# A change to a kernel

A Trainium2 kernel in raw Bass. Each change is traced through the code before it is run; then its result is given, and at the end why.

## The inputs

The reference program's inputs, by name, type and shape:

~~~text
x: float32 [4, 256, 256]
fside_BxSxS_0: float32 [4, 256, 256]
cond_512: float32 [4, 64]
L0_cond_w: float32 [256]
L0_cond_u: float32 [256]
L0_attn_W: float32 [256, 256]
L0_attn_g1: float32 [16]
L0_attn_g2: float32 [16]
L0_attn_g3: float32 [16]
L0_cond2_w: float32 [256]
L0_cond2_u: float32 [256]
L0_ffn_weight: bfloat16 [256, 256]
L0_ffn_bias: bfloat16 [256]
L1_cond_w: float32 [256]
L1_cond_u: float32 [256]
L1_attn_w_q: float32 [256, 256]
L1_attn_w_k: float32 [256, 256]
L1_attn_w_v: float32 [256, 256]
L1_attn_w_o: float32 [256, 256]
L1_cond2_w: float32 [256]
L1_cond2_u: float32 [256]
L1_ffn_w1: float32 [1024, 256]
L1_ffn_w2: float32 [256, 1024]
~~~

## The kernel

This version passes the check below. Parts that the changes do not touch are left out, as marked.

~~~python
from contextlib import ExitStack
import numpy as np
import concourse.bass as bass
from concourse import mybir
ALU = mybir.AluOpType
ACT = mybir.ActivationFunctionType
AX = mybir.AxisListType.X
F32 = mybir.dt.float32
BF16 = mybir.dt.bfloat16
F16 = mybir.dt.float16
UP = 1024.0
FP8 = mybir.dt.float8e4
P = 128
B, T, C = 4, 256, 256
HALF = C // P
TT = T // P
SEG = HALF * T
N = B * SEG
H, D = 16, 16
SLOT = 32
CH = 4
PAIRS = H // 2
LAYERS = 4
HID = 4 * C
EXP30 = float(np.exp(np.float32(30.0)))
# ... lines 26 to 29 left out
BLOCKED = -1e30
QSCALE = float(D) ** -0.5
# ... lines 32 to 43 stand in the diff
    "qkproj_done", "vproj_done", "v_ones", "rope_done", "qkp_done", "padq_done", "v1_done", "qtr_done", "qTb_done", "ktr_done",
    "kT1_done", "kTb_done", "mx_mm_done", "negmax_done", "qre_done", "qT1_done", "s1_done", "e1_done",
    "pv1_done", "rows1_done", "turned1_done", "y1_done", "ytr1_done", "yT1_done", "out1_done",
# ... lines 47 to 50 left out
def build(nc, xT_d, kT_d, vec_d, cond_d, gains_d, gcol_d, attn0_d, ffn0_d, bias0_d, attn1_d, w1_d, w2_d,
          ident_d, rope_d, out_d):
    ctx = ExitStack()
    with ctx:
        def sb(name, shape, dt=F32):
            return ctx.enter_context(nc.sbuf_tensor(name, shape, dt))
        S = {n: ctx.enter_context(nc.semaphore(n)) for n in LOADS + STEPS}
# ... lines 58 to 66 stand in the diff
        mid = sb("mid", [P, RING, 2, SEG])
        fwd = sb("fwd", [P, RING, 2, SEG])
        bwd = sb("bwd", [P, RING, 2, SEG])
# ... lines 70 to 74 left out
        fb = sb("fb", [P, B])
        dtf = sb("dtf", [P, B])
        ew = sb("ew", [P, LAYERS, HALF])
        dw = sb("dw", [P, LAYERS, HALF])
        dec = sb("dec", [P, LAYERS, B, HALF])
# ... lines 80 to 92 stand in the diff
        w8 = sb("w8", [P, HALF, C], BF16)
        w8q = sb("w8q", [P, HALF, C], FP8)
        bias8 = sb("bias8", [P, HALF], BF16)
        rope = sb("rope", [P, TT, 2, D])
        kp = sb("kp", [P, 2, 2 * TT * H, SLOT])
# ... lines 98 to 106 stand in the diff
        sq = kp[:, 0, TT * H:TT * H + TT * H // 2, :].rearrange("p a b -> p (a b)")
        ss = sb("ss", [P, TT * H])
        rs = sb("rs", [P, TT * H])
# ... lines 110 to 123 left out
        rot1 = [G[1][:, i * SEG:(i + 1) * SEG].rearrange("p (h d) -> p h d", d=D) for i in range(2)]
        rot2 = [G[1][:, (2 + i) * SEG:(3 + i) * SEG].rearrange("p (h d) -> p h d", d=D) for i in range(2)]
        w1a = G[0][:, :].rearrange("p (h n c) -> p h n c", h=HALF, n=4)
# ... lines 127 to 134 stand in the diff
        xrnd = [fwd[:, 0, i, :].rearrange("p (u c) -> p u c", u=TT) for i in range(2)]
        xqb = [mid[:, 0, i, 0:SEG // 2].bitcast(BF16).rearrange("p (u c) -> p u c", u=TT) for i in range(2)]
        xqT = [bwd[:, 0, i // 2, (i % 2) * SEG // 2:(i % 2 + 1) * SEG // 2].bitcast(BF16)
# ... lines 138 to 144 left out
        hqT = [kT[:, HID + i * HID // 2:HID + (i + 1) * HID // 2].bitcast(BF16) for i in range(2)]
        PS = ctx.enter_context(nc.psum_tensor("PS", [P, 4, 512], F32))
        PM = ctx.enter_context(nc.psum_tensor("PM", [P, 2, 512], F32))
# ... lines 148 to 157 stand in the diff
        def steps1(p, lag):
            return [n for at, n in WKV1.items() if at + lag == p]
# ... lines 160 to 163 left out
        def vt_col(buf, row):
            return vt[:, buf, row, :]
# ... lines 166 to 171 stand in the diff
        AT_K = (-13, -9, 3, 11)
        TILES = B * TT
# ... lines 174 to 192 left out
        def due(slots, p):
            return [i for i, at in enumerate(slots) if at == p]
# ... lines 195 to 198 left out
        def _(sp):
# ... lines 200 to 215 left out
            sp.wait_ge(S["scan_done"], 4 * LAYERS * B)
            sp.wait_ge(S["m_done"], LAYERS * B)
            sp.dma_start(w1f, w1_d).then_inc(S["ld_w1"], 16)
            sp.dma_start(w2f, w2_d).then_inc(S["ld_w2"], 16)
# ... lines 220 to 225 left out
        def _(pool):
            count = [0]
            def link(ins):
                count[0] += 1
                ins.then_inc(S["pool_chain"], 1)
                pool.wait_ge(S["pool_chain"], count[0])
            def wkv(n):
                l, b, r = wkv_at(n)
                pool.wait_ge(S["mv_done"], n + 1)
                pool.wait_ge(S["scan_done"], 4 * n + 2)
                nc.gpsimd.dma_start(fwd[:, r], mid[:, r], accum_op=ALU.add).then_inc(S[f"mid_added{r}"], 16)
# ... lines 237 to 253 stand in the diff
            pool.wait_ge(S["decay_exp"], 2)
            for l in range(LAYERS):
                nc.gpsimd.tensor_tensor(dec[:, l], dw[:, l, None, :].broadcast_to([P, B, HALF]),
                                        dtf[:, :, None].broadcast_to([P, B, HALF]),
                                        ALU.mult).then_inc(S["decay_ready"], 1)
# ... lines 259 to 277 stand in the diff
            for u in range(TT):
                at = D + 1 + u
                link(nc.gpsimd.memset(kp[half[1], :, TT * H + u * H:TT * H + (u + 1) * H, at:at + 1], BLOCKED))
                link(nc.gpsimd.memset(kp[half[0], :, u * H:(u + 1) * H, at:at + 1], 1.0))
            for b in range(2):
                nc.gpsimd.memset(kp[:, b, kq, D:D + 1], 0.0).then_inc(S["padq_done"], 1)
            wkv(10)
            for p in SLOTS1:
                if p + 3 in AT_QK[2:]:
                    b = AT_QK.index(p + 3)
                    pool.wait_ge(S["qre_done"], b - 1)
                    nc.gpsimd.memset(kp[:, b % 2, kq, D:D + 1], 0.0).then_inc(S["padq_done"], 1)
# ... lines 290 to 292 left out
        def _(act):
            nc.scalar.preload_act_table_set("exp_and_others")
            def tanh(s, b):
                if s == 0:
                    act.wait_ge(S[f"ld_x{b}"], 16)
                else:
                    act.wait_ge(S["x_done"], B * (s - 1) + b + 1)
                if s == 1:
                    act.wait_ge(S["proj0_done"], b + 1)
# ... lines 302 to 305 left out
                nc.scalar.activation(sg[:, seg(b)], xT[:, seg(b)], ACT.Tanh, scale=0.5).then_inc(S["tanh_done"], 1)
            def prepare(n):
                l, b, r = wkv_at(n)
                if RING <= n < RING + EARLY:
                    act.wait_ge(S["den_early"], n - RING + 1)
                elif n >= RING + EARLY:
                    act.wait_ge(S[f"mid_added{r}"], added(n - RING))
                for h in range(HALF):
                    nc.scalar.activation(mid[:, r, 0, h * T:(h + 1) * T], kT[:, seg(b, h * T, T)], ACT.Exp,
                                         bias=vec[:, 1, l, h:h + 1]).then_inc(S["prep_done"], 1)
                if n == 0:
                    act.wait_ge(S["decay_ready"], 1 + LAYERS)
                if n >= 2:
                    act.wait_ge(S["scan_done"], 4 * (n - 1))
                nc.scalar.activation(DT[n % 2][:, 0:SEG].rearrange("p (h t) -> p h t", t=T)[:, :, 1:T],
                                     dec[:, l, b, :, None].broadcast_to([P, HALF, T - 1]),
                                     ACT.Copy).then_inc(S["prep_done"], 1)
            def wkv(n):
                l, b, r = wkv_at(n)
                if n < EARLY:
                    act.wait_ge(S["den_early"], n + 1)
                else:
                    act.wait_ge(S[f"back_added{r}"], added(n))
                nc.scalar.activation(fwd[:, r, 0], fwd[:, r, 0], ACT.Ln, bias=lnmin[:]).then_inc(S["ln_done"], 1)
                act.wait_ge(S["ln_done"], n + 1)
# ... lines 331 to 337 stand in the diff
                    act.wait_ge(S["decay_exp"], 1)
                    nc.scalar.activation(dw[:], ew[:], ACT.Exp, scale=-1.0).then_inc(S["decay_exp"], 1)
                    act.wait_ge(S["cond_sum"], 1)
                    nc.scalar.activation(cth[:], csum[:], ACT.Tanh, scale=0.5).then_inc(S["cond_tanh"], 1)
                    act.wait_ge(S["decay_edge"], 2)
# ... lines 343 to 345 left out
                tanh(0, b)
            nc.scalar.preload_act_table_set("natural_log_exp_and_others")
# ... lines 348 to 359 stand in the diff
                act.wait_ge(S["pads_set"], 3)
                nc.scalar.activation(rs[:], ss[:], ACT.Ln, scale=1.0 / D, bias=epsc[:]).then_inc(S["rs0_done"], 1)
                act.wait_ge(S["rs0_done"], 2 * b + 1)
                nc.scalar.activation(rs[:], rs[:], ACT.Exp, scale=-0.5).then_inc(S["rs0_done"], 1)
            def kT_copy(b):
                act.wait_ge(S["ktr0_done"], b + 1)
                if b >= 2:
                    act.wait_ge(S["qk0_done"], PAIRS * (b - 1))
# ... lines 368 to 390 stand in the diff
                    prepare(n)
                if p < B * PAIRS:
                    act.wait_ge(S["qk0_done"], p + 1)
                    if p >= 4:
                        act.wait_ge(S["pv0_done"], (p - 4) // 2 + 1)
                    if p % 2 == 0:
                        nc.scalar.activation(E[:, p % 4], PS[:, 2 * (p % 2):2 * (p % 2) + 2, :], ACT.Exp,
                                             bias=negc[:], scale=escale[:]).then_inc(S["e0_done"], 1)
                    else:
                        q = p // 2
                        if q >= 2:
                            act.wait_ge(S["vcols_done"], q - 1)
                        for i in range(2):
# ... lines 404 to 418 stand in the diff
            tanh(1, B - 1)
            for b in range(B):
                act.wait_ge(S["ffn0_done"], b + 1)
                nc.scalar.activation(y8[:, b], PS[:, b, :], ACT.Copy, scale=sc8[:, 5:6]).then_inc(S["y8_done"], 1)
# ... lines 423 to 449 left out
            for p in SLOTS1:
# ... lines 451 to 467 left out
                if 0 <= p < B * PAIRS:
                    if p >= 4:
                        act.wait_ge(S["pv1_done"], (p - 4) // 2 + 1)
                    for i in range(2):
                        act.wait_ge(S["s1_done"], 2 * p + i + 1)
                        nc.scalar.activation(E[:, p % 4, i, 0:384], PS[:, i, 0:384], ACT.Exp,
                                             scale=QSCALE).then_inc(S["e1_done"], 1)
# ... lines 475 to 482 stand in the diff
                    nc.scalar.activation(vt[:, bb % 3, :, 0:D], PM[:, 0, :].rearrange("p (h d) -> p h d", d=D),
                                         ACT.Copy).then_inc(S["v1_done"], 1)
                for bb in due(AT_Q, p):
# ... lines 486 to 488 left out
                    nc.scalar.activation(qTb[bb % 2], PM[:].rearrange("p k (c t) -> p (k c) t", t=T),
                                         ACT.Copy).then_inc(S["qTb_done"], 1)
                for bb in due(AT_K, p):
# ... lines 492 to 496 left out
                    nc.scalar.activation(kTb[bb % 2], PM[:].rearrange("p k (c t) -> p (k c) t", t=T),
                                         ACT.Copy).then_inc(S["kTb_done"], 1)
                    nc.scalar.activation(kT1[bb % 3][:], PM[:].rearrange("p k (c t) -> p (k c) t", t=T),
                                         ACT.Copy).then_inc(S["kT1_done"], 1)
                if j == 5 and 0 <= b + 1 < B:
# ... lines 502 to 505 left out
                    nc.scalar.activation(qT1[bb % 2][:, :, :], PM[:].rearrange("p k (c t) -> p (k c) t", t=T),
                                         ACT.Copy).then_inc(S["qT1_done"], 1)
# ... lines 508 to 510 left out
        def _(dve):
            count = [0]
            def link(ins):
                count[0] += 1
                ins.then_inc(S["dve_chain"], 1)
                dve.wait_ge(S["dve_chain"], count[0])
            def gate(n):
                l, b, r = wkv_at(n)
                dve.wait_ge(S["rec_done"], n + 1)
                if n < EARLY:
                    dve.wait_ge(S["num_early"], n + 1)
                nc.vector.scalar_tensor_tensor(G[l][:, seg(b)], fwd[:, r, 0], 1e8, fwd[:, r, 1], ALU.min,
                                               ALU.mult).then_inc(S["gate_ready"], 1)
            def inputs(n):
# ... lines 525 to 554 stand in the diff
                link(nc.vector.tensor_tensor(fwd[:, r, i], fwd[:, r, i], bwd[:, r, i], ALU.add))
                dve.wait_ge(S["mv_done"], n + 1)
# ... lines 557 to 563 stand in the diff
                for n in steps(p, 2):
                    for i in range(2):
                        behind(n, i)
            def gated(s, b):
                dve.wait_ge(S["tanh_done"], B * s + b + 1)
# ... lines 569 to 588 stand in the diff
                nc.vector.scalar_tensor_tensor(khl[b % 2], khigh[b % 2], gcol[:, 2:3], rows, ALU.mult,
                                               ALU.add).then_inc(S["qT0_done"], 1)
                nc.vector.scalar_tensor_tensor(qlow[b % 2], rows, gq[:], qhigh[b % 2], ALU.mult,
                                               ALU.subtract).then_inc(S["qT0_done"], 1)
            def residual(done, n, s, b):
                dve.wait_ge(S[done], n)
                nc.vector.tensor_tensor(xT[:, seg(b)], PM[:, 1, :], xT[:, seg(b)], ALU.add).then_inc(S["x_done"], 1)
            dve.wait_ge(S["ld_cond"], 16)
            nc.vector.tensor_reduce(csum[:], cond[:], AX, ALU.add).then_inc(S["cond_sum"], 1)
# ... lines 598 to 608 left out
            dve.wait_ge(S["cond_sum"], 1)
            link(nc.vector.tensor_tensor(gg, gains[:, 0], gains[:, 1], ALU.mult))
            link(nc.vector.tensor_reduce(gmax[:], gg, AX, ALU.max, apply_absolute_value=True))
            link(nc.vector.tensor_scalar(gmax[:], gmax[:], 1e-30, None, ALU.max))
            nc.vector.tensor_scalar(negc[:], gmax[:], -(D ** 0.5), None, ALU.mult)
# ... lines 614 to 634 stand in the diff
                b, c = divmod(q, CH)
                dve.wait_ge(S["sums_done"], q + 1)
# ... lines 637 to 660 stand in the diff
                link(nc.vector.tensor_reduce(pm[:, b:b + 1], sg[:, seg(b)], AX, ALU.max, apply_absolute_value=True))
            def weight8():
# ... lines 663 to 665 left out
                link(nc.vector.reciprocal(sc8[:, 6:7], sc8[:, 2:3]))
                nc.vector.tensor_scalar(w8q[:], w8[:], sc8[:, 6:7], None, ALU.mult,
# ... lines 668 to 675 stand in the diff
                    gated_max(p - B * PAIRS - 5)
                if 1 <= p <= B * PAIRS and (p - 1) % 2 == 0:
# ... lines 678 to 694 stand in the diff
                    link(nc.vector.tensor_copy(identb[:], ident[:]))
# ... lines 696 to 704 left out
            for b in range(B):
                nc.vector.tensor_scalar(xq8[:, seg(b)], sg[:, seg(b)], sc8[:, 7:8], None,
                                        ALU.mult, saturate=False).then_inc(S["xq8_done"], 1)
            for b in range(B):
# ... lines 709 to 712 left out
                nc.vector.tensor_tensor(xT[:, seg(b)], xT[:, seg(b)], y8[:, b], ALU.add).then_inc(S["x_done"], 1)
                if 1 <= b <= 2:
                    gated(2, b - 1)
            def rotary(b, u):
# ... lines 717 to 722 left out
                rows, hd = 2 * H, D // 2
# ... lines 724 to 726 left out
                nc.vector.tensor_tensor(rot2[u][:, :, hd:D], ps[:, :, 0:hd],
                                        rope[:, u, 1, None, hd:D].broadcast_to([P, rows, hd]),
                                        ALU.mult).then_inc(S["rope_done"], 1)
                dve.wait_ge(S["rope_done"], TT * b + u + 1)
                dve.wait_ge(S["padq_done"], b + 1)
                for n in range(2):
                    nc.vector.tensor_tensor(kp[:, b % 2, (n * TT + u) * H:(n * TT + u + 1) * H, 0:D],
                                            rot1[u][:, n * H:(n + 1) * H, :], rot2[u][:, n * H:(n + 1) * H, :],
                                            ALU.add).then_inc(S["qkp_done"], 1)
# ... lines 736 to 744 left out
            def heads_out(q):
# ... lines 746 to 758 stand in the diff
                dve.wait_ge(S["ld_w2"], 16)
                nc.vector.tensor_reduce(wsc[:, 1:2], w2f, AX, ALU.add,
                                        apply_absolute_value=True).then_inc(S["wabs_done"], 1)
            def weight_scale():
# ... lines 763 to 765 left out
                nc.vector.reciprocal(wsc[:, 4:6], wsc[:, 2:4]).then_inc(S["wscale_done"], 1)
# ... lines 767 to 871 left out
        def _(pe):
            def project0(b):
                pe.wait_ge(S["a_done"], b + 1)
                if b == 0:
                    pe.wait_ge(S["ld_attn0"], 16)
                else:
                    pe.wait_ge(S["qT0_done"], 2 * b)
                for u in range(TT):
                    for k in range(HALF):
                        ins = nc.tensor.matmul(PM[:, 0, u * C:(u + 1) * C], sg[:, seg(b, k * T + u * P, P)],
                                               w0[:, 0, k, :], start=(k == 0), stop=(k == HALF - 1))
                ins.then_inc(S["proj0_done"], 1)
            def turn(b, first, done, wait):
                for s, n in wait:
                    pe.wait_ge(S[s], n)
                for c in range(CH):
                    for u in range(TT):
                        src = kp[:, b % 2, first + u * H + 4 * c:first + u * H + 4 * c + 4, :]
                        at = (c % 2) * T + u * P
                        ins = nc.tensor.transpose(PM[:, c // 2, at:at + P], src.rearrange("p g s -> p (g s)"), ident[:])
                ins.then_inc(S[done], 1)
            def scores0(p):
                b, j = divmod(p, PAIRS)
                c = j // 2
                if j == 0:
                    pe.wait_ge(S["qT0_done"], 2 * b + 2)
                if p >= 2:
                    pe.wait_ge(S["e0_done"], exps(p - 1))
                for u in range(TT):
                    for i in range(2):
                        r = SLOT * (2 * (j % 2) + i)
                        for n, q in enumerate((qhigh, qlow)):
                            ins = nc.tensor.matmul(PS[:, 2 * (p % 2) + i, u * T:(u + 1) * T],
                                                   khl[b % 2][r:r + SLOT, c, u * P:(u + 1) * P],
                                                   q[b % 2][r:r + SLOT, c, :], start=(n == 0), stop=(n == 1))
                ins.then_inc(S["qk0_done"], 1)
# ... lines 908 to 918 stand in the diff
            def turn_rows(q, ready, done):
# ... lines 920 to 923 left out
                ins.then_inc(S[done], 1)
            def turn_y(b, done, wait):
                for s, n in wait:
                    pe.wait_ge(S[s], n)
                for h in range(HALF):
                    for u in range(TT):
                        ins = nc.tensor.transpose(PM[:, 1, h * T + u * P:h * T + (u + 1) * P],
                                                  ytok[:, u, h * P:(h + 1) * P], ident[:])
                ins.then_inc(S[done], 1)
            def project_out(w, ready, n, done):
                pe.wait_ge(S[ready], n)
                for o in range(HALF):
                    for k in range(HALF):
                        ins = nc.tensor.matmul(PM[:, 1, o * T:(o + 1) * T], w[:, k, o * P:(o + 1) * P], yT[:, k, :],
                                               start=(k == 0), stop=(k == HALF - 1))
                ins.then_inc(S[done], 1)
# ... lines 940 to 945 left out
            for p in range(SLOTS0):
                b, j = divmod(p, PAIRS)
# ... lines 948 to 964 stand in the diff
                    nc.tensor.matmul(PM[:, 0, 0:P], sc8[:, 0:1].broadcast_to([P, P]), ident[:],
# ... lines 966 to 1058 left out
            def token_rows(b):
# ... lines 1060 to 1066 left out
                for n, tile in enumerate((sg, xT)):
                    for u in range(TT):
                        for k in range(HALF):
                            at = u * C + k * P
                            ins = nc.tensor.transpose(PM[:, n, at:at + P], tile[:, seg(b, k * T + u * P, P)], ident[:])
                ins.then_inc(S["tok_done"], 1)
            def turn_x(b):
                pe.wait_ge(S["xqb_done"], b + 1)
                for u in range(TT):
                    for k in range(HALF):
                        at = (u * HALF + k) * P
# ... lines 1078 to 1174 left out
def kernel(x, fside_BxSxS_0, cond_512, L0_cond_w, L0_cond_u, L0_attn_W, L0_attn_g1, L0_attn_g2, L0_attn_g3,
           L0_cond2_w, L0_cond2_u, L0_ffn_weight, L0_ffn_bias, L1_cond_w, L1_cond_u, L1_attn_w_q, L1_attn_w_k,
           L1_attn_w_v, L1_attn_w_o, L1_cond2_w, L1_cond2_u, L1_ffn_w1, L1_ffn_w2):
    import concourse.bacc as bacc
    from concourse.bass_utils import run_bass_kernel_spmd
# ... lines 1180 to 1196 stand in the diff
        "attn1": np.stack([_by_rows(A(w).T, HALF) for w in (L1_attn_w_q, L1_attn_w_k, L1_attn_w_v, L1_attn_w_o)], 2),
        "w1": _by_rows(A(L1_ffn_w1).T, HALF).reshape(P, -1),
# ... lines 1199 to 1209 left out
~~~

## The check

Each version is built for the chip and then run in the instruction-level simulator with its race detector on. The run must end, and the outputs must be finite and agree with the reference within bounds. A version can fail by a data race, a semaphore race, a deadlock, NaN or inf, wrong values, a read of memory that it has not written, or a refusal by the build. The simulator fills memory that was never written with NaN and refuses most reads of bytes that still belong to an earlier tile. The race detector takes semaphore waits and drains, with what follows from them, as order. Queue order serves between TensorE's matmuls and transposes, except in the row-tile case below; on another engine it does not order a compute instruction's write after an earlier compute instruction's read, whatever the distance. It also counts as data races, when nothing orders them, two engines on one PSUM bank and 32-partition quadrant, reads included; two matmuls from different row tiles of one tiling mode into one bank and quadrant; and two Pool instructions in which different Q7 cores both read or both write the same 16 partitions, the cores being counted from each operand's start partition. A wait on an engine's compute instruction covers its earlier compute instructions. Most reads of SBUF or PSUM bytes last written under another tensor's name are refused, padding included.

## Change 1, to the kernel above

~~~diff
--- before.py
+++ after.py
@@ -32,12 +32,12 @@
 LOADS = ["ld_k0", "ld_k1", "ld_k2", "ld_k3", "ld_x0", "ld_x1", "ld_x2", "ld_x3", "ld_vec", "ld_cond",
          "ld_ident", "ld_gains", "ld_gcol", "ld_attn0", "ld_ffn0", "ld_attn1", "ld_rope", "ld_w1", "ld_w2"]
 STEPS = [
-    "cond_sum", "cond_tanh", "decay_exp", "ek_raw", "ekv_done", "decay_ready", "decay_edge", "prep_done",
+    "cond_sum", "cond_tanh", "decay_exp", "ek_raw", "ekv_done", "decay_ready", "decay_edge", "prep_done", "ek_edge", "vf_done",
     "pool_chain", "dve_chain", "act_chain", "pads_set",
     "m_done", "mv_done", "scan_done", "den_early", "num_early", "mid_added0", "mid_added1", "mid_added2", "back_added0", "back_added1",
     "back_added2", "ln_done", "rec_done", "gate_ready",
     "tanh_done", "a_done", "x_done",
-    "proj0_done", "sq0_done", "ss0_done", "rs0_done", "k0_done", "v0_done", "ktr0_done", "kT0_done", "qT0_done",
+    "proj0_done", "sq0_done", "ss0_done", "rs0_done", "k0_done", "ktr0_done", "kT0_done", "qT0_done",
     "gains_done", "ln_bias","qk0_done", "e0_done", "sums_done", "pv0_done", "y0_done", "ytr0_done", "yT0_done",
     "out0_done", "vcols_done", "rows0_done", "turned0_done",
     "amax_done", "w8max_done", "w8bc_done", "w8_done", "xmax_done", "xbc_done", "xq8_done", "ffn0_done", "y8_done",
@@ -58,9 +58,9 @@
         xT = sb("xT", [P, N])
         kT = sb("kT", [P, N])
         sg = sb("sg", [P, N])
-        ek = sb("ek", [P, N])
+        ek = sb("ek", [P, N + B + 1])
         vf = sb("vf", [P, N])
-        ekv = sb("ekv", [P, N])
+        ekv = sb("ekv", [P, N + B + 1])
         G = [sb(f"G{l}", [P, N]) for l in range(LAYERS)]
         RING = 3
         DT = [sb(f"DT{i}", [P, SEG + 8]) for i in range(2)]
@@ -80,13 +80,13 @@
         ident = sb("ident", [P, P])
         identb = sb("identb", [P, P], BF16)
         ones = sb("ones", [P, P])
-        gains = sb("gains", [P, 3, D])
+        gains = sb("gains", [P, 2, D])
         gg = cond[:, 3, 0:D]
         gmax = sb("gmax", [P, 1])
         negc = sb("negc", [P, 1])
         epsc = sb("epsc", [P, 1])
         lnmin = sb("lnmin", [P, 1])
-        gcol = sb("gcol", [P, 3])
+        gcol = sb("gcol", [P, 4])
         gq = sb("gq", [P, 1])
         escale = sb("escale", [P, 1])
         w0 = sb("w0", [P, 2, HALF, C])
@@ -98,9 +98,9 @@
         TP = [sb(f"TP{i}", [P, CH, T]) for i in range(4)]
         E = sb("E", [P, 4, 2, 2 * T])
         vt = sb("vt", [P, 3, TT * H, 2 * D])
-        rsum = sb("rsum", [P, 2, 4, TT])
-        rrec = sb("rrec", [P, 4, 4, TT])
-        ytmp = sb("ytmp", [P, TT, 4, D])
+        rsum = sb("rsum", [P, 2, TT, 4])
+        rrec = sb("rrec", [P, 4, TT, 4])
+        ytmp = sb("ytmp", [P, 2, TT * 4, D])
         yc = sb("yc", [P, 2, T])
         ytok = sb("ytok", [P, TT, C])
         yT = sb("yT", [P, HALF, T])
@@ -127,8 +127,8 @@
         otile = mid[:, 2, 0, :].rearrange("p (i c) -> p i c", i=2)
         xq8 = E[:, 0, 0, :].bitcast(FP8)
         y8 = E[:, 1, :, :].rearrange("p r c -> p (r c)").bitcast(BF16).rearrange("p (b c) -> p b c", b=B)
-        w1f = ek[:, :]
-        w2f = ekv[:, :]
+        w1f = ek[:, 0:N]
+        w2f = ekv[:, 0:N]
         w1q = vf[:, 0:N // 2].bitcast(BF16)
         w2q = vf[:, N // 2:N].bitcast(BF16)
         x3tok = [G[2][:, i * SEG:(i + 1) * SEG].rearrange("p (u c) -> p u c", u=TT) for i in range(B)]
@@ -148,10 +148,12 @@
         PO = ctx.enter_context(nc.psum_tensor("PO", [P, 2, 512], F32))
         def seg(b, lo=0, n=SEG):
             return slice(b * SEG + lo, b * SEG + lo + n)
+        def padded(b, shift=0):
+            return slice(b * (SEG + 1) + 1 + shift, b * (SEG + 1) + 1 + shift + SEG)
         def wkv_at(n):
             return n // B, n % B, n % RING
-        EARLY = 2
-        WKV0 = {4 * i: EARLY + i for i in range(PAIRS)}
+        EARLY = 1
+        WKV0 = {4 * i: 2 + i for i in range(PAIRS)}
         WKV1 = {-18: 10, -12: 11, -6: 12, -2: 13, 2: 14, 5: 15}
         def steps0(p, lag):
             return [n for at, n in WKV0.items() if at + lag == p]
@@ -166,6 +168,16 @@
         def head_rows(c, g):
             return 4 * c + g
         SLOTS0 = B * PAIRS + 9
+        GATED0 = (None, 2, 7, 15)
+        PROJ0 = (None, 2, 8, 16)
+        RMS0 = (None, 3, 9, 17)
+        NORMED0 = (None, 4, 10, 18)
+        TURN0 = (None, 5, 11, 19)
+        COPY0 = (None, 6, 12, 20)
+        LOW0 = (None, 6, 13, 21)
+        TURN_Y0 = (14, 22, 30, 37)
+        PROJ_OUT0 = (15, 23, 31, 38)
+        RESIDUAL0 = (16, 24, 32, 40)
         AT_QK = (-16, -12, 0, 8)
         AT_V = (-15, -11, 1, 9)
         AT_Q = (-14, -10, 2, 10)
@@ -237,17 +249,12 @@
                 pool.wait_ge(S[f"mid_added{r}"], added(n))
                 pool.wait_ge(S["scan_done"], 4 * n + 4)
                 nc.gpsimd.dma_start(fwd[:, r], bwd[:, r], accum_op=ALU.add).then_inc(S[f"back_added{r}"], 16)
-            def v_rows(b):
-                pool.wait_ge(S["k0_done"], b + 1)
-                if b >= 2:
-                    pool.wait_ge(S["pv0_done"], CH * (b - 1))
-                nc.gpsimd.tensor_tensor(vt[:, b % 2, :, 0:D], kp[:, b % 2, 0:TT * H, 0:D],
-                                        gains[:, 2, None, :].broadcast_to([P, TT * H, D]),
-                                        ALU.mult).then_inc(S["v0_done"], 1)
             nc.gpsimd.memset(lnmin[:], 2.0 ** -60).then_inc(S["ln_bias"], 1)
             nc.gpsimd.memset(epsc[:], EPS_RMS).then_inc(S["pads_set"], 1)
             for i in range(2):
                 nc.gpsimd.memset(DT[i][:, 0:SEG + 1:T], 0.0).then_inc(S["decay_edge"], 1)
+            for tile in (ek, ekv):
+                nc.gpsimd.memset(tile[:, 0:N + B + 1:SEG + 1], 0.0).then_inc(S["ek_edge"], 1)
             pool.wait_ge(S["cond_tanh"], 1)
             nc.gpsimd.tensor_scalar(fb[:], cth[:], 0.05, 0.45, ALU.mult, ALU.add).then_inc(S["decay_ready"], 1)
             link(nc.gpsimd.tensor_scalar(dtf[:], cth[:], 0.25, 0.75, ALU.mult, ALU.add))
@@ -259,19 +266,16 @@
             nc.gpsimd.memset(kp[:, 0], 0.0).then_inc(S["pads_set"], 1)
             nc.gpsimd.memset(kp[:, 1], 0.0).then_inc(S["pads_set"], 1)
             nc.gpsimd.memset(ones[:], 1.0).then_inc(S["pads_set"], 1)
-            pool.wait_ge(S["gains_done"], 1)
-            v_rows(0)
+            nc.gpsimd.memset(vt[:, :, :, D:2 * D], 1.0).then_inc(S["v_ones"], 1)
+            for n in range(EARLY, min(WKV0.values())):
+                wkv(n)
             for p in range(B * PAIRS):
-                if p % PAIRS == 4 and p // PAIRS + 1 < B:
-                    v_rows(p // PAIRS + 1)
                 for n in steps0(p, 0):
                     wkv(n)
             pool.wait_ge(S["ktr0_done"], B)
-            pool.wait_ge(S["v0_done"], B)
             half = slice(0, P // 2), slice(P // 2, P)
             kq, kk = slice(0, TT * H), slice(TT * H, 2 * TT * H)
             pool.wait_ge(S["pv0_done"], B * CH)
-            nc.gpsimd.memset(vt[:, :, :, D:2 * D], 1.0).then_inc(S["v_ones"], 1)
             link(nc.gpsimd.memset(kp[:, 0, kk, :], 0.0))
             link(nc.gpsimd.memset(kp[:, :, kk, D:D + 1], 1.0))
             link(nc.gpsimd.memset(kp[:, :, :, D + 1:D + 1 + TT], 0.0))
@@ -331,7 +335,7 @@
                 nc.scalar.activation(fwd[:, r, 0], fwd[:, r, 0], ACT.Exp, scale=-1.0).then_inc(S["rec_done"], 1)
             for b in range(B):
                 act.wait_ge(S[f"ld_k{b}"], 16)
-                nc.scalar.activation(ek[:, seg(b)], kT[:, seg(b)], ACT.Exp).then_inc(S["ek_raw"], 1)
+                nc.scalar.activation(ek[:, padded(b)], kT[:, seg(b)], ACT.Exp).then_inc(S["ek_raw"], 1)
                 if b == 0:
                     act.wait_ge(S["ld_vec"], 16)
                     nc.scalar.activation(ew[:], vec[:, 0], ACT.Exp).then_inc(S["decay_exp"], 1)
@@ -348,12 +352,15 @@
             act.wait_ge(S["ln_bias"], 1)
             wkv(0)
             prepare(2)
-            def rms(b):
+            for b in range(1, B):
+                nc.scalar.activation(vf[:, seg(b)], kT[:, seg(b)], ACT.Copy, scale=fb[:, b:b + 1]).then_inc(S["vf_done"], 1)
+            def square0(b):
                 act.wait_ge(S["proj0_done"], b + 1)
                 if b >= 1:
                     act.wait_ge(S["ss0_done"], b)
                 act.wait_ge(S["pads_set"], 2)
                 nc.scalar.activation(sq, PM[:, 0, :], ACT.Square).then_inc(S["sq0_done"], 1)
+            def rms(b):
                 act.wait_ge(S["ss0_done"], b + 1)
                 if b >= 1:
                     act.wait_ge(S["k0_done"], b)
@@ -368,23 +375,25 @@
                 rows = PM[:].rearrange("p k (c t) -> p (k c) t", t=T)
                 nc.scalar.activation(khigh[b % 2], rows, ACT.Copy).then_inc(S["kT0_done"], 1)
                 nc.scalar.activation(qhigh[b % 2], rows, ACT.Copy, scale=gq[:]).then_inc(S["kT0_done"], 1)
-            def yT_copy(b, turned, used, done):
+            def yT_copy(b, turned, used, done, scale=1.0):
                 act.wait_ge(S[turned], b + 1)
                 if b >= 1:
                     act.wait_ge(S[used], b)
                 nc.scalar.activation(yT[:], PM[:, 1, :].rearrange("p (h t) -> p h t", h=HALF),
-                                     ACT.Copy).then_inc(S[done], 1)
+                                     ACT.Copy, scale=scale).then_inc(S[done], 1)
             def rows_copy(q, ready, used, done):
                 act.wait_ge(S[ready], q + 1)
                 if q >= 2:
                     act.wait_ge(S[used], q - 1)
                 nc.scalar.activation(yc[:, q % 2], PO[:, q % 2, 0:T], ACT.Copy).then_inc(S[done], 1)
+            square0(0)
             rms(0)
-            wkv(1)
             act.wait_ge(S["gains_done"], 1)
             kT_copy(0)
             for p in range(SLOTS0):
                 b, j = divmod(p, PAIRS)
+                if p == 2:
+                    wkv(1)
                 for n in steps0(p, 6):
                     wkv(n)
                 for n in steps0(p, -1):
@@ -404,15 +413,17 @@
                             for v in range(TT):
                                 nc.scalar.activation(E[:, p % 4, i, v * T:(v + 1) * T], PS[:, 2 + i, v * T:(v + 1) * T],
                                                      ACT.Exp, bias=negc[:], scale=escale[:],
-                                                     accum_out=rsum[:, q % 2, 2 + i, v:v + 1]).then_inc(S["e0_done"], 1)
+                                                     accum_out=rsum[:, q % 2, v, 2 + i:3 + i]).then_inc(S["e0_done"], 1)
                 if p % 2 == 0 and 0 <= p // 2 - 2 < B * CH:
                     rows_copy(p // 2 - 2, "pv0_done", "turned0_done", "rows0_done")
-                if j == 2 and b + 1 < B:
-                    rms(b + 1)
-                if j == 5 and b + 1 < B:
-                    kT_copy(b + 1)
-                if j == 7 and 1 <= b <= B:
-                    yT_copy(b - 1, "ytr0_done", "out0_done", "yT0_done")
+                for bb in due(RMS0, p):
+                    square0(bb)
+                for bb in due(NORMED0, p):
+                    rms(bb)
+                for bb in due(COPY0, p):
+                    kT_copy(bb)
+                for bb in due(PROJ_OUT0, p):
+                    yT_copy(bb, "ytr0_done", "out0_done", "yT0_done", gcol[:, 3:4])
                 if p == B * PAIRS + 3:
                     for bb in range(B - 1):
                         tanh(1, bb)
@@ -475,8 +486,6 @@
                 if p % 2 == 0 and 0 <= p // 2 - 2 < B * CH:
                     rows_copy(p // 2 - 2, "pv1_done", "turned1_done", "rows1_done")
                 for bb in due(AT_V, p):
-                    if bb == 0:
-                        act.wait_ge(S["pv0_done"], B * CH)
                     act.wait_ge(S["vproj_done"], bb + 1)
                     if bb >= 3:
                         act.wait_ge(S["pv1_done"], CH * (bb - 2))
@@ -525,30 +534,34 @@
                 l, b, r = wkv_at(n)
                 if l == 0:
                     dve.wait_ge(S["ek_raw"], b + 1)
-                    dve.wait_ge(S["decay_ready"], 1)
-                    link(nc.vector.tensor_scalar(vf[:, seg(b)], kT[:, seg(b)], fb[:, b:b + 1], None, ALU.mult))
-                    link(nc.vector.tensor_scalar(ek[:, seg(b)], ek[:, seg(b)], EXP30, None, ALU.min))
-                    nc.vector.tensor_tensor(ekv[:, seg(b)], ek[:, seg(b)], vf[:, seg(b)],
+                    if b == 0:
+                        dve.wait_ge(S["decay_ready"], 1)
+                        link(nc.vector.tensor_scalar(vf[:, seg(b)], kT[:, seg(b)], fb[:, b:b + 1], None, ALU.mult))
+                    else:
+                        dve.wait_ge(S["vf_done"], b)
+                    link(nc.vector.tensor_scalar(ek[:, padded(b)], ek[:, padded(b)], EXP30, None, ALU.min))
+                    nc.vector.tensor_tensor(ekv[:, padded(b)], ek[:, padded(b)], vf[:, seg(b)],
                                             ALU.mult).then_inc(S["ekv_done"], 1)
                 dve.wait_ge(S["prep_done"], 3 * (n + 1))
-                nc.vector.scalar_tensor_tensor(mid[:, r, 0], mid[:, r, 0], EXP30, ek[:, seg(b)], ALU.min,
-                                               ALU.subtract).then_inc(S["m_done"], 1)
+                nc.vector.tensor_scalar(mid[:, r, 0], mid[:, r, 0], EXP30, None, ALU.min).then_inc(S["m_done"], 1)
                 dve.wait_ge(S["m_done"], n + 1)
                 nc.vector.tensor_tensor(mid[:, r, 1], mid[:, r, 0], vf[:, seg(b)], ALU.mult).then_inc(S["mv_done"], 1)
+                if n == 0:
+                    dve.wait_ge(S["ek_edge"], 2)
                 if n >= RING:
                     dve.wait_ge(S["gate_ready"], n + 1 - RING)
                 dve.wait_ge(S["ekv_done"], b + 1)
             def ahead(n, i):
                 l, b, r = wkv_at(n)
                 src = (ek, ekv)[i]
-                nc.vector.tensor_tensor_scan(fwd[:, r, i], DT[n % 2][:, 0:SEG], src[:, seg(b)], 0.0, ALU.mult,
-                                             ALU.add).then_inc(S["scan_done"], 1)
+                nc.vector.tensor_tensor_scan(fwd[:, r, i], src[:, padded(b, -1)], DT[n % 2][:, 0:SEG], 0.0, ALU.add,
+                                             ALU.mult).then_inc(S["scan_done"], 1)
             def behind(n, i):
                 l, b, r = wkv_at(n)
                 src = (ek, ekv)[i]
-                nc.vector.tensor_tensor_scan(bwd[:, r, i][:, ::-1], DT[n % 2][:, 1:SEG + 1][:, ::-1],
-                                             src[:, seg(b)][:, ::-1], 0.0, ALU.mult,
-                                             ALU.add).then_inc(S["scan_done"], 1)
+                nc.vector.tensor_tensor_scan(bwd[:, r, i][:, ::-1], src[:, padded(b, 1)][:, ::-1],
+                                             DT[n % 2][:, 1:SEG + 1][:, ::-1], 0.0, ALU.add,
+                                             ALU.mult).then_inc(S["scan_done"], 1)
             def summed(n, i, done):
                 r = n % RING
                 dve.wait_ge(S["scan_done"], 4 * n + 2 + 2 * i)
@@ -557,7 +570,8 @@
                 nc.vector.tensor_tensor(fwd[:, r, i], fwd[:, r, i], mid[:, r, i], ALU.add).then_inc(S[done], 1)
             def wkv(steps, p):
                 for n in steps(p, 0):
-                    inputs(n)
+                    if n != 2:
+                        inputs(n)
                 for n in steps(p, 1):
                     for i in range(2):
                         ahead(n, i)
@@ -569,20 +583,20 @@
                 dve.wait_ge(S["gate_ready"], B * s + b + 1)
                 nc.vector.scalar_tensor_tensor(sg[:, seg(b)], sg[:, seg(b)], 1.0, G[s][:, seg(b)], ALU.add,
                                                ALU.mult).then_inc(S["a_done"], 1)
-            def normed(b):
+            def squares(b):
                 dve.wait_ge(S["sq0_done"], b + 1)
                 nc.vector.tensor_reduce(ss[:], sq.rearrange("p (h d) -> p h d", d=D), AX, ALU.add).then_inc(S["ss0_done"], 1)
+            def normed(b):
                 dve.wait_ge(S["rs0_done"], 2 * b + 2)
                 dve.wait_ge(S["pads_set"], 3)
                 if b >= 2:
                     dve.wait_ge(S["ktr0_done"], b - 1)
-                    dve.wait_ge(S["v0_done"], b - 1)
-                for n in range(2):
-                    ins = nc.vector.scalar_tensor_tensor(kp[:, b % 2, 0:TT * H, n * D:(n + 1) * D],
-                                                         PM[:, 0, :].rearrange("p (h d) -> p h d", d=D), UP,
-                                                         rs[:, :, None].broadcast_to([P, TT * H, D]),
-                                                         ALU.mult, ALU.mult)
-                ins.then_inc(S["k0_done"], 1)
+                    dve.wait_ge(S["pv0_done"], CH * (b - 1))
+                nc.vector.scalar_tensor_tensor(kp[:, b % 2, 0:TT * H, :].rearrange("p h (n d) -> p h n d", n=2),
+                                               PM[:, 0, :].rearrange("p (h d) -> p h d", d=D)[:, :, None, :]
+                                               .broadcast_to([P, TT * H, 2, D]), UP,
+                                               rs[:, :, None, None].broadcast_to([P, TT * H, 2, D]),
+                                               ALU.mult, ALU.mult).then_inc(S["k0_done"], 1)
             def low_parts(b):
                 dve.wait_ge(S["kT0_done"], 2 * b + 2)
                 rows = PM[:].rearrange("p k (c t) -> p (k c) t", t=T)
@@ -614,21 +628,20 @@
             nc.vector.tensor_scalar(escale[:], gmax[:], D ** -0.5 / UP ** 2, None, ALU.mult)
             link(nc.vector.reciprocal(gq[:], gmax[:]))
             link(nc.vector.tensor_scalar(gq[:], gq[:], gcol[:, 0:1], gcol[:, 1:2], ALU.mult, ALU.mult))
-            nc.vector.tensor_scalar(gains[:, 2], gains[:, 2], 1 / UP, None, ALU.mult).then_inc(S["gains_done"], 1)
+            nc.vector.tensor_scalar(gcol[:, 3:4], gcol[:, 3:4], 1 / UP, None, ALU.mult).then_inc(S["gains_done"], 1)
             inputs(1)
-            ahead(1, 0)
+            for i in range(2):
+                ahead(1, i)
+            squares(0)
             behind(1, 0)
             normed(0)
-            summed(1, 0, "den_early")
-            ahead(1, 1)
             behind(1, 1)
+            inputs(2)
             low_parts(0)
-            summed(1, 1, "num_early")
-            gate(1)
             def sums(p):
                 q = p // 2
                 dve.wait_ge(S["e0_done"], exps(p + 1))
-                ins = nc.vector.tensor_reduce(rsum[:, q % 2, 0:2, :],
+                ins = nc.vector.tensor_reduce(rsum[:, q % 2, :, 0:2].rearrange("p v i -> p i v"),
                                               E[:, p % 4].rearrange("p i (v t) -> p i v t", v=TT), AX, ALU.add)
                 ins.then_inc(S["sums_done"], 1)
             def v_over_sums(q):
@@ -637,24 +650,28 @@
                 dve.wait_ge(S["e0_done"], exps(2 * q + 2))
                 link(nc.vector.reciprocal(rrec[:, q % 4], rsum[:, q % 2]))
                 if c == 0:
-                    dve.wait_ge(S["v0_done"], b + 1)
-                rows = vt[:, b % 2].rearrange("p (v h) e -> p v h e", v=TT)[:, :, 4 * c:4 * c + 4, :]
+                    dve.wait_ge(S["ktr0_done"], b + 1)
+                rows = kp[:, b % 2, 0:TT * H].rearrange("p (v h) e -> p v h e", v=TT)[:, :, 4 * c:4 * c + 4, :]
                 nc.vector.tensor_tensor(rows[:, :, :, D:2 * D], rows[:, :, :, 0:D],
-                                        rrec[:, q % 4].rearrange("p g v -> p v g")[:, :, :, None]
-                                        .broadcast_to([P, TT, 4, D]), ALU.mult).then_inc(S["vcols_done"], 1)
+                                        rrec[:, q % 4, :, :, None].broadcast_to([P, TT, 4, D]),
+                                        ALU.mult).then_inc(S["vcols_done"], 1)
             def group_out(q):
                 b, c = divmod(q, CH)
-                rows = PO[:, q % 2, T:2 * T].rearrange("p (u g e) -> p u g e", u=TT, g=4)
+                rows = PO[:, :, T:2 * T].rearrange("p n (a e) -> p n a e", e=2 * D)
                 dve.wait_ge(S["turned0_done"], q + 1)
-                if q >= 1:
-                    dve.wait_ge(S["y0_done"], q)
+                if q >= 2:
+                    dve.wait_ge(S["y0_done"], q // 2)
                 link(nc.vector.tensor_tensor(ytmp[:], rows[:, :, :, 0:D],
-                                             rrec[:, q % 4].rearrange("p g u -> p u g")[:, :, :, None]
-                                             .broadcast_to([P, TT, 4, D]), ALU.mult))
-                if b >= 1 and c == 0:
+                                             rrec[:, (q - 1) % 4:(q - 1) % 4 + 2].rearrange("p n u g -> p n (u g)")[:, :, :, None]
+                                             .broadcast_to([P, 2, TT * 4, D]), ALU.mult))
+                if b >= 1 and c == 1:
                     dve.wait_ge(S["ytr0_done"], b)
-                nc.vector.tensor_tensor(ytok[:, :, c * 64:(c + 1) * 64].rearrange("p u (g d) -> p u g d", g=4),
-                                        rows[:, :, :, D:2 * D], ytmp[:], ALU.add).then_inc(S["y0_done"], 1)
+                for n in range(2):
+                    at = (c - 1 + n) * 4 * D
+                    ins = nc.vector.tensor_tensor(ytok[:, :, at:at + 4 * D].rearrange("p u (g d) -> p u g d", g=4),
+                                                  rows[:, n, :, D:2 * D].rearrange("p (u g) d -> p u g d", u=TT),
+                                                  ytmp[:, n].rearrange("p (u g) d -> p u g d", u=TT), ALU.add)
+                ins.then_inc(S["y0_done"], 1)
             def gated_max(b):
                 gated(1, b)
                 dve.wait_ge(S["a_done"], B + b + 1)
@@ -668,8 +685,8 @@
                                         saturate=False).then_inc(S["w8_done"], 1)
             for p in range(SLOTS0):
                 b, j = divmod(p, PAIRS)
-                if j == 6 and b + 1 < B:
-                    low_parts(b + 1)
+                for bb in due(LOW0, p):
+                    low_parts(bb)
                 if p == (B - 1) * PAIRS + 1:
                     weight8()
                 if B * PAIRS + 5 <= p < 2 * B + B * PAIRS:
@@ -678,17 +695,21 @@
                     sums(p - 1)
                 if p % 2 == 0 and 0 <= p // 2 - 1 < B * CH:
                     v_over_sums(p // 2 - 1)
-                if p % 2 == 0 and 0 <= p // 2 - 3 < B * CH:
+                if p % 4 == 0 and 1 <= p // 2 - 3 < B * CH:
                     group_out(p // 2 - 3)
-                if j == 0 and b + 1 < B:
-                    gated(0, b + 1)
-                if j == 2 and b + 1 < B:
-                    normed(b + 1)
-                if j == 0 and b >= 2:
-                    residual("out0_done", b - 1, 0, b - 2)
+                if p == 2:
+                    gate(1)
                 for n in steps0(p, 7):
                     gate(n)
+                for bb in due(GATED0, p):
+                    gated(0, bb)
+                for bb in due(RESIDUAL0, p):
+                    residual("out0_done", bb + 1, 0, bb)
                 wkv(steps0, p)
+                for bb in due(RMS0, p):
+                    squares(bb)
+                for bb in due(NORMED0, p):
+                    normed(bb)
                 if p == 2:
                     dve.wait_ge(S["ld_ffn0"], 32)
                     dve.wait_ge(S["ld_ident"], 16)
@@ -746,13 +767,13 @@
                 b, c = divmod(q, CH)
                 rows = PO[:, q % 2, T:2 * T].rearrange("p (u g e) -> p u g e", u=TT, g=4)
                 dve.wait_ge(S["turned1_done"], q + 1)
-                link(nc.vector.reciprocal(rrec[:, q % 4].rearrange("p g u -> p u g"), rows[:, :, :, D]))
+                link(nc.vector.reciprocal(rrec[:, q % 4], rows[:, :, :, D]))
                 if b >= 1 and c == 0:
                     dve.wait_ge(S["ytr1_done"], b)
                 nc.vector.tensor_tensor(ytok[:, :, c * 64:(c + 1) * 64].rearrange("p u (g d) -> p u g d", g=4),
                                         rows[:, :, :, 0:D],
-                                        rrec[:, q % 4].rearrange("p g u -> p u g")[:, :, :, None]
-                                        .broadcast_to([P, TT, 4, D]), ALU.mult).then_inc(S["y1_done"], 1)
+                                        rrec[:, q % 4, :, :, None].broadcast_to([P, TT, 4, D]),
+                                        ALU.mult).then_inc(S["y1_done"], 1)
             def weight_abs():
                 dve.wait_ge(S["ld_w1"], 16)
                 link(nc.vector.tensor_reduce(wsc[:, 0:1], w1f, AX, ALU.add, apply_absolute_value=True))
@@ -908,11 +929,9 @@
             def values0(q):
                 b, c = divmod(q, CH)
                 pe.wait_ge(S["vcols_done"], q + 1)
-                if q >= 2:
-                    pe.wait_ge(S["y0_done"], q - 1)
                 for v in range(TT):
                     for g in range(4):
-                        ins = nc.tensor.matmul(PO[SLOT * g:SLOT * (g + 1), q % 2, 0:T], vt[:, b % 2, v * H + 4 * c + g, :],
+                        ins = nc.tensor.matmul(PO[SLOT * g:SLOT * (g + 1), q % 2, 0:T], kp[:, b % 2, v * H + 4 * c + g, :],
                                                E[:, (2 * q + g // 2) % 4, g % 2, v * T:(v + 1) * T],
                                                start=(v == 0), stop=(v == TT - 1))
                 ins.then_inc(S["pv0_done"], 1)
@@ -948,17 +967,19 @@
                 if p < B * PAIRS:
                     scores0(p)
                 if p % 2 == 1 and 0 <= (p - 5) // 2 < B * CH:
+                    if p >= 9:
+                        pe.wait_ge(S["y0_done"], ((p - 5) // 2) // 2)
                     turn_rows((p - 5) // 2, "rows0_done", "turned0_done")
                 if p % 2 == 1 and 0 <= (p - 3) // 2 < B * CH:
                     values0((p - 3) // 2)
-                if j == 1 and b + 1 < B:
-                    project0(b + 1)
-                if j == 4 and b + 1 < B:
-                    turn(b + 1, 0, "ktr0_done", [("k0_done", b + 2)] + ([("x_done", b - 1)] if b >= 2 else []))
-                if j == 6 and 1 <= b <= B:
-                    turn_y(b - 1, "ytr0_done", [("y0_done", CH * b), ("qT0_done", 2 * min(b + 2, B))])
-                if j == 7 and 1 <= b <= B:
-                    project_out(w0[:, 1], "yT0_done", b, "out0_done")
+                for bb in due(PROJ0, p):
+                    project0(bb)
+                for bb in due(TURN0, p):
+                    turn(bb, 0, "ktr0_done", [("k0_done", bb + 1)] + ([("x_done", bb - 2)] if bb >= 3 else []))
+                for bb in due(TURN_Y0, p):
+                    turn_y(bb, "ytr0_done", [("y0_done", 2 * (bb + 1)), ("qT0_done", 2 * min(bb + 3, B))])
+                for bb in due(PROJ_OUT0, p):
+                    project_out(w0[:, 1], "yT0_done", bb + 1, "out0_done")
                 if p == (B - 1) * PAIRS:
                     pe.wait_ge(S["qT0_done"], 2 * B)
                     pe.wait_ge(S["w8max_done"], 1)
@@ -1180,17 +1201,18 @@
     A = np.asarray
     vec = np.stack([A(v) for v in (L0_cond_w, L0_cond2_w, L1_cond_w, L1_cond2_w,
                                    L0_cond_u, L0_cond2_u, L1_cond_u, L1_cond2_u)])
-    gcol = np.zeros((4, 2, D, 3), np.float32)
+    gcol = np.zeros((4, 2, D, 4), np.float32)
     gcol[..., 0] = A(L0_attn_g1)
     gcol[..., 1] = A(L0_attn_g2)
     gcol[:, 1, :, 2] = -1.0
+    gcol[..., 3] = A(L0_attn_g3)
     data = {
         "xT": _channel_major(A(x)),
         "kT": _channel_major(A(fside_BxSxS_0)),
         "vec": vec.reshape(2, LAYERS, HALF, P).transpose(3, 0, 1, 2),
         "cond": A(cond_512),
-        "gains": np.stack([A(L0_attn_g1), A(L0_attn_g2), A(L0_attn_g3)]),
-        "gcol": gcol.reshape(P, 3),
+        "gains": np.stack([A(L0_attn_g1), A(L0_attn_g2)]),
+        "gcol": gcol.reshape(P, 4),
         "attn0": np.stack([_by_rows(A(L0_attn_W).T, HALF), _by_rows(A(L0_attn_W), HALF)], 1),
         "ffn0": _by_rows(A(L0_ffn_weight).T, HALF),
         "bias0": A(L0_ffn_bias).reshape(HALF, P).T,
~~~

### Trace

1. Hunks in order.
- STEPS gains `ek_edge` and `vf_done` and loses `v0_done`.
- `ek` and `ekv` become N + B + 1 = 2053 wide; `gains` shrinks to 2 rows, `gcol` grows to 4 columns.
- `rsum`, `rrec` are reordered to (v, i); `ytmp` holds two q. `w1f`, `w2f` slice 0:N.
- `padded` is new; EARLY goes from 2 to 1; attention-0 slot tables are new.
- Pool: `v_rows` removed, edge memsets added, the `vt` ones memset moved up, `wkv(1)` added.
- ACT: `ek[:, padded(b)]`, `vf` scaling for b = 1..3, `square0` split from `rms`, `wkv(1)` at p == 2, yT scaled by `gcol[:, 3:4]`.
- DVE: exclusive scans, `mid` without `ek`, `squares`/`normed` split, `group_out` takes two q, slots moved.
- PE: `values0` reads `kp` and loses its `y0_done` wait; the slot loop gains one before `turn_rows`.
- Host: `gcol` and `gains` repacked.

2. Are the padding bytes written before the first scan? With SEG = 512 the memset takes columns 0, 513, 1026, 1539, 2052, five per tile. `padded(0)` is 1..512, `padded(3)` is 1540..2051. Shift -1 for b = 0 starts on pad 0; shift +1 for b = 3 ends on pad 2052. `dve.wait_ge(S["ek_edge"], 2)` at n == 0 stands before the first scan and covers both tiles.

3. `vf`: ACT writes b = 1..3 after `wkv(0)` and `prepare(2)`. `fb` comes from Pool under `decay_ready`, and `prepare(0)` has waited for `1 + LAYERS`. DVE waits `vf_done` b for segment b. Ordered.

4. EARLY = 1, ring slots. Pool `wkv(1)` wants `mv_done` 2 and `scan_done` 6, then 8; the DVE reaches 8 with `behind(1, 1)` ahead of its slot loop. ACT `wkv(1)` at p == 2 waits on `back_added1`, and DVE `gate(1)` at p == 2 on `rec_done` 2. `prepare(3)` takes `den_early` 1; `prepare(4)` at p = 7 takes `mid_added1`. `inputs(2)` needs `prep_done` 9, from `prepare(2)`, which needs only `scan_done` 4. No cycle shows. The function `added` is left out.

5. PM bank 1 under the new tables. `turn_y(0)` at p = 14 waits `qT0_done` 6, reached by `low_parts(2)` at p = 13. `turn(3)` at 19 waits `x_done` 1, from `residual` 0 at 16. `turn_y(2)` at 30 waits `y0_done` 6, which `group_out(11)` gives at p = 28, behind `residual` 1 at p = 24 on the same engine; a wait on an engine's compute instruction covers its earlier compute instructions. `residual` 3 at p = 40 is inside SLOTS0 = 41. All close.

6. `group_out` counts. It runs at p = 8, 12, ..., 36 with q = 1, 3, ..., 15, so `y0_done` runs 1..8, and `turn_y(b)` wanting 2(b + 1) agrees. `rrec[:, (q - 1) % 4:(q - 1) % 4 + 2]` starts at 0 or 2, inside four slots.

7. PO ownership. PO is `[P, 2, 512]` F32, so each q % 2 is one 2 KiB bank. `values0(q)` writes `PO[SLOT * g:SLOT * (g + 1), q % 2, 0:T]`, all four quadrants. `turn_rows` presumably fills the T:2T half (its body is partly left out). `group_out(q)` now reads `PO[:, :, T:2 * T]`, both banks. Which wait keeps `values0` off a bank that `group_out` reads, now that `if q >= 2: pe.wait_ge(S["y0_done"], q - 1)` is gone?

First trip, PE at p = 7: `scores0(7)`; (p - 5) // 2 = 1, and `if p >= 9` is false, so no `y0_done` wait; `turn_rows(1)` raises `turned0_done` to 2; then `values0(2)` waits only for `vcols_done` 3 and writes PO bank 0. `vcols_done` 3 comes from `v_over_sums(2)` at DVE p = 6.

DVE at p = 8: `v_over_sums(3)`, then `group_out(1)`, waiting `turned0_done` 2. It reads T:2T of banks 0 and 1. So the eight matmuls of `values0(2)` in bank 0 directly follow the transposes whose completion releases the DVE read of bank 0.

8. Does another chain order the two? PE after DVE: `vcols_done` 3 precedes `group_out(1)` on the DVE, so it covers nothing of it. DVE after PE: this would need `pv0_done` 3 or something behind it. `v_over_sums(3)` needs `e0_done` `exps(8)`, ACT's slot 7. That slot waits `qk0_done` 8 (before `turn_rows(1)` on PE), `pv0_done` (7 - 4) // 2 + 1 = 2 and `vcols_done` 2. `rows_copy(2)`, the first ACT work to wait for `pv0_done` 3, stands at p = 8 after those exps. `gate(2)` at DVE p = 7 follows ACT `wkv(2)` at p = 6, also earlier. Neither direction is ordered.

9. Is it only the first trip? Middle trip p = 11: the new wait is `y0_done` 3 // 2 = 1, then `turn_rows(3)`, then `values0(4)` into bank 0, while `group_out(3)` at p = 12 reads bank 0 and gives `y0_done` 2. Again open. Late trip p = 31: wait 13 // 2 = 6, `turn_rows(13)`, `values0(14)` into bank 0, against `group_out(13)` at p = 32. The odd trips are safe: at p = 9 the wait for `y0_done` 1 precedes `values0(3)` into bank 1. At p = 35 there is no further `values0`.

Columns 0:T and T:2T are disjoint, but that does not help: the Trainium skill's PSUM page states that a TensorE write and a VectorE read in one bank and quadrant collide even at disjoint columns, and must be guarded by bank and quadrant.

10. The scans' arithmetic. Before, F and B each included ek[t] and `mid` was m - ek, so the total was strict neighbours + ek + m. After, `ahead` gives X[t] = (X[t-1] + ek[t-1]) * DT[t], without ek[t]; `behind` likewise; and `mid` is m alone. The total is strict neighbours + m. One ek[t] is missing from the denominator, and ek·vf from the numerator. The printed lines add it nowhere else, so values would seem to shift too; how far against the bounds is unseen.

11. `kp` in place of `vt`: `normed` writes both D halves and `turn` transposes them; `v_over_sums` overwrites the upper half after `ktr0_done` b + 1. `normed(b)` for b >= 2 waits `pv0_done` CH(b - 1). Closed. The g3/UP scale rides on yT through `gcol[:, 3:4]`, ready under `gains_done`. Closed.

12. Weighing. The unordered PO bank 0 pair, `values0(2)` against `group_out(1)`, lies on the path of every run, recurs for even q from 2 to 14, and is met before any output comparison. The missing ek would show only at the end, as wrong values. The forecast is a data race of the PSUM bank kind.

Verdict before the run: it fails with a data race (chance of passing: 4 in 100).

### Result

The version was refused by the build.

~~~text
AssertionError: scalar_tensor_tensor: in0 lowers to [[1024, 128], [16, 32], [0, 2], [1, 16]], which has 3 free dimensions of more than one element; the compiler back end takes at most two besides the partition dimension (contiguous dimensions merge: slice or rearrange the operand so that they do, or issue one scalar_tensor_tensor per outer index) (the compiler back end: "ScalarTensorTensor instruction requires 2D or 3D inputs")
  line 1229, in kernel: build(nc, *args, out)
  line 519, in build: @block.vector
  line 637, in _: normed(0)
  line 595, in normed: nc.vector.scalar_tensor_tensor(kp[:, b % 2, 0:TT * H, :].rearrange("p h (n d) -> p h n d", n=2),
~~~

## Trying a fix

The build refuses `in0` of the `scalar_tensor_tensor` in `normed(0)`. Its pattern is partition [1024, 128], then `[16, 32]` for the TT * H = 32 rows, `[0, 2]` for the new repeat of the PM rows, and `[1, 16]` for D. The zero step keeps the row and D dimensions from merging, so three free dimensions remain and the message allows two. The change folded the earlier loop over `n` into one instruction, with `[:, :, None, :]` and `broadcast_to([P, TT * H, 2, D])`; `rs` gained a fourth dimension too. The repair has to write both D halves with operands of at most two free dimensions. One instruction per half does that, as the message suggests, with `k0_done` raised once, by the second. No other printed `scalar_tensor_tensor` gained a dimension; the four-dimensional operands of `group_out` belong to `tensor_tensor`.

~~~diff
--- before.py
+++ after.py
@@ -593,9 +593,10 @@
                     dve.wait_ge(S["ktr0_done"], b - 1)
                     dve.wait_ge(S["pv0_done"], CH * (b - 1))
-                nc.vector.scalar_tensor_tensor(kp[:, b % 2, 0:TT * H, :].rearrange("p h (n d) -> p h n d", n=2),
-                                               PM[:, 0, :].rearrange("p (h d) -> p h d", d=D)[:, :, None, :]
-                                               .broadcast_to([P, TT * H, 2, D]), UP,
-                                               rs[:, :, None, None].broadcast_to([P, TT * H, 2, D]),
-                                               ALU.mult, ALU.mult).then_inc(S["k0_done"], 1)
+                for n in range(2):
+                    ins = nc.vector.scalar_tensor_tensor(kp[:, b % 2, 0:TT * H, n * D:(n + 1) * D],
+                                                         PM[:, 0, :].rearrange("p (h d) -> p h d", d=D), UP,
+                                                         rs[:, :, None].broadcast_to([P, TT * H, D]),
+                                                         ALU.mult, ALU.mult)
+                ins.then_inc(S["k0_done"], 1)
             def low_parts(b):
                 dve.wait_ge(S["kT0_done"], 2 * b + 2)
~~~

Each half now has operands of two free dimensions or fewer, and the wait on the second instruction's `k0_done` covers the first, so the refusal should go and the count stays one per batch. The build stopped before any simulation, so what steps 7 to 10 of the trace found is untouched: `values0(2)` against `group_out(1)` in PO bank 0, and the missing `ek` term. A data race in PO is the likely next message. Chance of passing: 5 in 100.

The patched version failed with a data race.

~~~text
PsumBankConflict: PSUM bank conflict (core 0): DVE READ(PO) and the earlier PE WRITE(PO) both use PSUM bank 6, partitions 0-31, and nothing orders them: the earlier instruction is PE instruction #113 and engine DVE is only synchronized with PE instructions through #108. Two engines may not access one 2048-byte PSUM bank within the same 32-partition quadrant at the same time, reads included and whether or not their bytes overlap (here partitions 0-31 on PE and 0-127 on DVE): the bank is one single-ported RAM per partition and the hardware does not arbitrate. On trn2 the NEFF runs to completion and NRT reports TRAINIUM_NC_ERROR_TYPE_PSUM_COLLISION (NRT_EXEC_COMPLETED_WITH_ERR, code 1004), a colliding read can return corrupted data and a colliding Activation or DVE write is mostly dropped; measured for every pairing of a PE write, an Activation read or write and a DVE read or write in one block, clean across quadrants and across banks. Order the two with a semaphore wait, or put them on different banks. (neuron-cc's scheduler fences such pairs, in a pass concourse does not run; Tile ser
~~~

### A second try, on top of the first

The refusal is gone, so the first try cured its fault; the race it hid is the one of steps 7 to 9. PS fills banks 0 to 3 and PM 4 and 5, so bank 6 is `PO[:, 0]`: `values0(2)` writes it in PE slot 7, while `group_out(1)`, released by `turned0_done` 2, reads both PO banks. The DVE is synchronized only through PE #108, the conflicting write is #113; the message is cut at its end. The change dropped the `y0_done` wait of `values0`. As `group_out` raises one count per pair, `values0(q)` from q = 2 needs count `q // 2`. The wait before `turn_rows` starts at p = 9 and stands before `values0` by one pair too few for even q. Step 10's fault is mended too: both scans now exclude `ek`, formerly counted twice and subtracted once, so `mid` must add it once.

~~~diff
--- before.py
+++ after.py
@@ -544,5 +544,6 @@
                                             ALU.mult).then_inc(S["ekv_done"], 1)
                 dve.wait_ge(S["prep_done"], 3 * (n + 1))
-                nc.vector.tensor_scalar(mid[:, r, 0], mid[:, r, 0], EXP30, None, ALU.min).then_inc(S["m_done"], 1)
+                nc.vector.scalar_tensor_tensor(mid[:, r, 0], mid[:, r, 0], EXP30, ek[:, padded(b)], ALU.min,
+                                               ALU.add).then_inc(S["m_done"], 1)
                 dve.wait_ge(S["m_done"], n + 1)
                 nc.vector.tensor_tensor(mid[:, r, 1], mid[:, r, 0], vf[:, seg(b)], ALU.mult).then_inc(S["mv_done"], 1)
@@ -931,4 +932,6 @@
                 b, c = divmod(q, CH)
                 pe.wait_ge(S["vcols_done"], q + 1)
+                if q >= 2:
+                    pe.wait_ge(S["y0_done"], q // 2)
                 for v in range(TT):
                     for g in range(4):
~~~

`values0(2)` now waits for `group_out(1)`, and the same holds for every even q up to 14; `rows_copy(q + 1)` follows through `pv0_done`. The risk is a deadlock: `group_out(1)` first needs `v_over_sums(3)`, whose exps need `scores0(7)` and `pv0_done` 2, both ahead of the new wait, and the later trips close alike. With `ek` added once, the totals equal the earlier kernel's. Left-out lines and further races in the moved slots remain the doubt. Chance of passing: 66 in 100.

The patched version passed the check.

The run confirms that the patched version builds, races nowhere and keeps its values within bounds; it was not run on a chip. The patch cures the refusal and the PO race. No run tested the `ek` hunk alone, so the missing term stays arithmetic. Given up are the merged instruction in `normed`, the plain `tensor_scalar` for `mid`, and `values0` at even q overlapping `group_out`. The wait before `turn_rows` is now redundant and could go.

## Why change 1 failed

The compiler back end takes at most two free dimensions of more than one element in a `scalar_tensor_tensor`, once contiguous ones have merged; the rule comes from the message. Before the change the loop over `n` kept each operand within it.

The first repair showed a second fault. By the Trainium skill's PSUM page, two engines must be kept apart by bank and quadrant, disjoint columns included. Before the change `group_out(q)` read only `PO[:, q % 2, T:2 * T]`, and the `y0_done` wait for q - 1 in `values0(q)` held the next write to that bank behind it. A read of both banks needs the next `values0` held as well.

On a chip. The build refuses this version, so no program exists and nothing reaches a chip.

The trace in hindsight. Step 11 went wrong. It closed the merged instruction with "`normed` writes both D halves" and looked at where the bytes go, never at whether the operand shapes are legal. The printed diff replaced two instructions on three-axis operands by one on four-axis operands; writing out in0's steps would have shown the axis that cannot merge.

Steps 7 to 9 recount but for one detail of step 8: the first ACT work to wait for `pv0_done` 3 is the exp of slot 8, ((8 - 4) // 2 + 1 = 3), ahead of `rows_copy(2)`; it still comes after slot 7, so the conclusion holds. The run of the first try bears it out: with the build fault gone, the race in PO bank 0 shows. Step 12 placed it ahead of every output comparison but missed that a build refusal comes before any race.

Step 10 stands on paper: one `ek[t]` is missing. The patched version adds it back in `mid` and passes, but no run shows what the version without it would have given.

To carry over. When two `scalar_tensor_tensor` instructions are merged through an inserted broadcast axis, write out each operand's steps and counts: a zero-step axis between two real ones does not merge, and for this instruction the build takes at most two free dimensions of more than one element, counted after contiguous ones merge. A refusal by the build hides every later fault, so a race found on paper still has to be mended.
